# Multi-head attention with normalised queries and keys, joined with gated feed-forward

A Trainium2 kernel in raw Bass, and a series of changes to it. Each change is traced through the code, then its result is given.

The kernel handles 4 sequences of 1024 rows as 8 units of 512 rows; units 0 and 1 are prepared before the main loop in `first_ws` and `second_ws`, and each later unit is prepared inside the body of an earlier one. A body runs 32 steps: TensorE writes score groups into a three-slot PSUM ring, ScalarE takes their exponentials into the eight-slot `probs` ring, and TensorE weighs the values into `heads_o`. VectorE and GpSimd normalise and split queries and keys into three bf16 parts, which the sync queue stores to `q_rows` and `k_rows` and loads back into `q_ring` and `k_ring`. The `misc` PSUM bank carries the projection, preparation and feed-forward results; TensorE hands it over with `main.filled` and VectorE gives it back with `main.free`. All ordering between engines is by explicit semaphores, with `Jobs` computing the counts to wait for.

## The inputs

The reference program's inputs, by name, type and shape:

~~~text
L0_attn_x: float32 [4, 1024, 128]
L0_attn_Wqkv: float32 [384, 128]
L0_attn_bqkv: float32 [384]
L0_attn_Wproj: float32 [128, 128]
L0_attn_bproj: float32 [128]
L0_attn_qn_w: float32 [8]
L0_attn_kn_w: float32 [8]
L0_ffn_w_gate: int32 [384, 128]
L0_ffn_w_up: int32 [384, 128]
L0_ffn_w_down: int32 [128, 384]
~~~

## The kernel

This version passes the check below. Parts that the changes do not touch are left out, as marked.

~~~python
from contextlib import ExitStack
import concourse.bass as bass
from concourse import mybir
F32 = mybir.dt.float32
BF16 = mybir.dt.bfloat16
I32 = mybir.dt.int32
U32 = mybir.dt.uint32
ALU = mybir.AluOpType
ACT = mybir.ActivationFunctionType
AX_X = mybir.AxisListType.X
AX_XY = mybir.AxisListType.XY
P = 128
D = 128
H = 16
HD = D // H
HIDDEN = 384
HC = HIDDEN // P
B, S = 4, 1024
UNIT = 512
T = UNIT // P
UNITS = B * S // UNIT
QUADS = H // 4
KT = S // P
STEPS = QUADS * KT
GROUPS = 2 * STEPS
PARTS = 3
ROWS = PARTS * PARTS * HD
KROWS = ROWS + PARTS
SRING = 3
PRING = 8
VW = 32
BLOCKS = UNIT // VW
LN_EPS = 1e-5
RMS_EPS = 1e-6
W_SCALE = 1.0 / 127.0
SCORE_SCALE = HD ** -0.5
SAFE_BOUND = 60.0
RSQRT_MAGIC = 1597463007.0
POST_JOBS = [(2, "proj", 0)]
PREP_JOBS = [(7, "qkv", 0), (8, "qkv", 1), (9, "qkv", 2), (10, "qkv", 3)]
FFN_JOBS = [(4, "gate", 0), (5, "gate", 1), (6, "gate", 2), (12, "up", 0), (14, "up", 1), (16, "up", 2),
            (26, "down", 0)]
DOWN_STEPS = {20: 0, 22: 1, 24: 2, 26: 3}
X_T_STEP, K_T_STEP, K_SPLIT_STEP, Q_T_STEP, Q_SPLIT_STEP = 1, 17, 19, 21, 25
GENERAL_JOBS = [(0, "xT", 0)] + [(1 + t, "qkv", t) for t in range(T)] + [(5, "kT", 1), (6, "qT", 0)]
FIRST_JOBS = [(0, "xT", 0)] + [(1 + t, "qkv", t) for t in range(T)] + [(5, "qT", 0), (6, "kT", 1), (7, "down", 0), (8, "down", 1)]
SECOND_JOBS = GENERAL_JOBS
TANH_GATE_GROUP = 16
TANH_Y_GROUP = 60
LATE_TANH_GROUP = 8
LATE_G2_STEP = 6
X_STATS_STEPS = (26, 28, 29)
RMS_STEPS = {11: (0, 1), 12: (2,), 13: (3, 4)}
class Jobs:
    def __init__(self, jobs, before):
        self.order = [(name, arg) for _, name, arg in sorted(jobs)]
        self.steps = [step for step, _, _ in sorted(jobs)]
        self.before = before
    def free(self, name, arg=0):
        return self.before + self.order.index((name, arg))
    def filled(self, name, arg=0):
        return self.before + self.order.index((name, arg)) + 1
    def at(self, step):
        return [job for job, s in zip(self.order, self.steps) if s == step]
def jobs_of(post, prep, before):
    return Jobs(POST_JOBS * post + (PREP_JOBS + FFN_JOBS) * prep, before)
N_GENERAL, N_POST, N_FIRST = len(GENERAL_JOBS), len(POST_JOBS), len(FIRST_JOBS)
N_NEXT = len(PREP_JOBS) + len(FFN_JOBS)
LAST_JOBS = Jobs(POST_JOBS, N_FIRST + (UNITS - 2) * N_NEXT + (UNITS - 1) * N_POST)
def slot_of(g):
    return 1 if g == GROUPS - 1 else g % SRING
def last_user(g):
    slot = slot_of(g)
    return next(k for k in range(g - 1, g - 6, -1) if slot_of(k % GROUPS) == slot)
def attention_ffn(nc, x, WqkvT, bqkv, WprojT, bproj, qn_w, kn_w, w_gateT, w_upT, w_downT, out, force_general=False):
    with ExitStack() as ctx:
        def sb(name, shape, dt=F32):
            return ctx.enter_context(nc.sbuf_tensor(name, shape, dt))
        def sem(name):
            return ctx.enter_context(nc.semaphore(name))
        q_rows = nc.dram_tensor("q_rows", (UNITS, H, HD, PARTS, UNIT), BF16, kind="Internal").ap()
        k_rows = nc.dram_tensor("k_rows", (B, PARTS, HD, H, S), BF16, kind="Internal").ap()
        shifts = nc.dram_tensor("shifts", (UNITS, PARTS, H, UNIT), BF16, kind="Internal").ap()
        scores = ctx.enter_context(nc.psum_tensor("scores", [P, SRING, 2, 512], F32))
        heads_o = ctx.enter_context(nc.psum_tensor("heads_o", [P, UNIT], F32))
        misc = ctx.enter_context(nc.psum_tensor("misc", [P, 512], F32))
# ... lines 87 to 128 left out
        class Workspace:
            def __init__(self, tag, room, bank, n, parts=None):
                self.bank = bank
                self.xn = room(tag + "xn", [P, T, D])
                self.xT = room(tag + "xT", [P, UNIT])
                self.qk = room(tag + "qk", [P, T, 2 * D])
                self.sq = room(tag + "sq", [P, T, 2 * D])
                self.qkn = self.sq
                self.full = room(tag + "full", [P, UNIT])
                self.rest = room(tag + "rest", [P, UNIT])
                self.parts = room(tag + "parts", [P, 2, PARTS, UNIT], BF16) if parts is None else parts
                self.rs_t, self.rs_y = rs_t[:, n, :], rs_y[:, n, :]
# ... lines 141 to 169 left out
        def tile(name, shape, dt=F32):
            return sb(name, shape, dt)[:]
# ... lines 172 to 217 left out
        K_STORED = PARTS * 16
        Q_STORED = 16
        W_DMAS = 4
        FFN_DMAS = 5
        HEAD_DMAS = 2 * PARTS
        KQ_DMAS = 2 * PARTS + 1
        ENGINES = 5
        x_v = x.rearrange("b (t p) c -> p (b t) c", p=P)
        out_v = out.rearrange("b (u t p) c -> (b u) p t c", p=P, t=T)
        def need(engine, semaphore, value):
            if not isinstance(value, int) or value > 0:
                engine.wait_ge(semaphore, value)
        block = ctx.enter_context(nc.Block())
        def run_bodies(engine, body):
            before = N_FIRST
            body(0, jobs_of(0, 1, before), post=False, prep=True, first=True)
            before += N_NEXT
            step = N_NEXT + N_POST
            with engine.Fori(0, UNITS - 3) as k:
                body(k + 1, jobs_of(1, 1, k * step + before), post=True, prep=True, first=False)
            before += (UNITS - 3) * step
            with engine.Fori(0, 2) as k:
                body(k + UNITS - 2, jobs_of(1, 0, k * N_POST + before), post=True, prep=False, first=False)
        first_jobs, second_jobs = Jobs(FIRST_JOBS, 0), Jobs(SECOND_JOBS, 0)
        def general_path(engine, run):
            engine.wait_ge(bound_ready, 1)
            flag = engine.value_load(unsafe[0:1, 0:1], min_val=0, max_val=1)
            with engine.If(flag > 0):
                run()
                engine.wait_ge(g_over, ENGINES)
        @block.sync
        def _(sp):
            for u in range(UNITS):
                sp.dma_start(x_all[:, u * T:(u + 1) * T, :], x_v[:, u * T:(u + 1) * T, :]).then_inc(
                    x_first if u < 2 else x_rest, 16)
            sp.sem_inc(out_stored, 16)
            sp.wait_ge(zeros_set, 1)
            sp.dma_start(shifts.rearrange("u a h s -> (u a h s)").rearrange("(p f) -> p f", p=P),
                         zeros.bitcast(BF16)).then_inc(shifts_zero, 16)
            def store_k_part(c, u, ws, s):
                dst = k_rows[bass.ds(u // 2, 1), c, :, :, bass.ds(u % 2 * UNIT, UNIT)]
                sp.dma_start(dst.rearrange("b d h s -> h d (b s)"), ws.parts[:, 1, c, :]).then_inc(s.k_stored, 16)
            def store_k(u, p, ws, s):
                sp.wait_ge(s.k_split, p + 1)
                for c in range(PARTS):
                    store_k_part(c, u, ws, s)
            def store_q(u, p, ws, s):
                sp.wait_ge(s.q_split, p + 1)
                sp.dma_start(q_rows[bass.ds(u, 1)].rearrange("u h d r s -> (u h d) r s"), ws.parts[:, 0, :, :]
                             ).then_inc(s.q_stored, 16)
            def load_q(i, heads, slot, n, done):
                src = q_rows[bass.ds(i, 1), heads, :, :, :].rearrange("u h d r s -> (u d r) h s")
                for c in range(PARTS):
                    sp.dma_start(q_ring[c * PARTS * HD:(c + 1) * PARTS * HD, slot, 0:n, :], src).then_inc(done, 16)
            def load_k(i, heads, slot, n, done):
                src = k_rows[bass.ds(i // 2, 1), :, :, heads, :].rearrange("b c d h s -> (b c d) h s")
                for r in range(PARTS):
                    sp.dma_start(k_ring[r:ROWS:PARTS, slot, 0:n, :], src).then_inc(done, 16)
            def load_shifts(i, q, done):
                sp.dma_start(q_ring[ROWS:KROWS, q, :, :], shifts[bass.ds(i, 1), :, 4 * q:4 * q + 4, :].rearrange(
                    "u a h s -> (u a) h s")).then_inc(done, 16)
            def load_quads(i, quads, first=False):
                for q in quads:
                    if not first:
                        sp.wait_ge(probs_used, (i - 1) * STEPS + KT * (q + 1))
                    heads = slice(4 * q, 4 * q + 4)
                    load_k(i, heads, q, 4, kq_loaded[q])
                    load_q(i, heads, q, 4, kq_loaded[q])
                    load_shifts(i, q, kq_loaded[q])
            def store_out(i):
                sp.wait_ge(out_ready, i + 1)
                sp.dma_start(out_v[bass.ds(i, 1)].rearrange("a p t c -> p (a t) c"), joined_x[:]).then_inc(out_stored, 16)
            sp.wait_ge(shifts_zero, 16)
            def run_general():
                sp.sem_inc(general.k_stored, K_STORED)
                sp.sem_inc(general.q_stored, Q_STORED)
                sp.sem_inc(g_stored, PARTS * 16)
                with sp.Fori(0, UNITS) as u:
                    store_k(u, u, first_ws, general)
                    store_q(u, u, first_ws, general)
                sp.wait_ge(general.k_stored, (UNITS + 1) * K_STORED)
                sp.wait_ge(general.q_stored, (UNITS + 1) * Q_STORED)
                with sp.Fori(0, UNITS) as u:
                    with sp.Fori(0, H) as h:
                        n = u * H + h
                        load_k(u, bass.ds(h, 1), 0, 1, g_loaded)
                        load_q(u, bass.ds(h, 1), 0, 1, g_loaded)
                        sp.wait_ge(g_shift, n + 2)
                        dst = shifts[bass.ds(u, 1), :, bass.ds(h, 1), :].rearrange("u a h (t p) -> p (u a h) t", p=P)
                        for a in range(PARTS):
                            sp.dma_start(dst[:, a, :], shift_parts[:, a, :], allow_slow_non_contiguous=True
                                         ).then_inc(g_stored, 16)
                sp.wait_ge(g_stored, (UNITS * H + 1) * PARTS * 16)
                sp.drain().then_inc(g_over, 1)
            general_path(sp, run_general)
            sp.wait_ge(part_ready, 2)
            store_k_part(0, 1, second_ws, second)
            store_q(0, 0, first_ws, main)
            sp.wait_ge(part_ready, 3)
            store_k_part(0, 0, first_ws, main)
            sp.wait_ge(second.k_second, 1)
            store_k_part(1, 1, second_ws, second)
            sp.wait_ge(second.k_split, 1)
            store_k_part(2, 1, second_ws, second)
            sp.wait_ge(main.k_second, 1)
            store_k_part(1, 0, first_ws, main)
            sp.wait_ge(main.k_split, 1)
            store_k_part(2, 0, first_ws, main)
            sp.wait_ge(ones_set, 1)
            sp.wait_ge(main.q_stored, Q_STORED)
            load_q(0, slice(0, 4), 0, 4, kq_loaded[0])
            load_shifts(0, 0, kq_loaded[0])
            sp.wait_ge(second.k_stored, K_STORED)
            sp.wait_ge(main.k_stored, K_STORED)
            load_k(0, slice(0, 4), 0, 4, kq_loaded[0])
            load_quads(0, range(1, QUADS), first=True)
            store_q(1, 0, second_ws, second)
            def body(i, jobs, post, prep, first):
                if not first:
                    sp.wait_ge(main.k_stored, (i + 1) * K_STORED if prep else (UNITS - 1) * K_STORED)
                    sp.wait_ge(main.q_stored, i * Q_STORED)
                    load_quads(i, range(QUADS))
                if post:
                    store_out(i - 1)
                if prep:
                    store_k(i + 2, i + 1, first_ws, main)
                    store_q(i + 2, i + 1, first_ws, main)
                if first:
                    sp.wait_ge(second.q_stored, Q_STORED)
            run_bodies(sp, body)
            store_out(UNITS - 1)
            sp.wait_ge(out_stored, (UNITS + 1) * 16)
            sp.wait_ge(main.k_stored, (UNITS - 1) * K_STORED)
            sp.wait_ge(main.q_stored, (UNITS - 1) * Q_STORED)
        @block.gpsimd
        def _(pool):
            nc.gpsimd.memset(ident[:], 0.0).then_inc(ident_zero, 1)
            pool.wait_ge(ident_zero, 1)
            nc.gpsimd.affine_select(out=ident[:], in_=ident[:], compare_op=ALU.not_equal, fill=1.0, base=0,
                                    pattern=[[-1, P]], channel_multiplier=1).then_inc(ident_ready, 1)
            pool.wait_ge(ident_ready, 1)
            nc.gpsimd.memset(k_ring[64:KROWS, :, :, :].bitcast(U32), 0x3F803F80).then_inc(ring_set, 1)
            pool.wait_ge(ring_set, 1)
            nc.gpsimd.memset(v_ring[:], 0.0).then_inc(ring_set, 1)
            pool.wait_ge(ring_set, 2)
            nc.gpsimd.memset(v_ring[:, :, :, :, HD:HD + 1], 1.0).then_inc(ones_set, 1)
            pool.wait_ge(ffn_loaded, FFN_DMAS * 16)
            nc.gpsimd.tensor_scalar(w_ffn[:], w_int, W_SCALE, None, ALU.mult).then_inc(w_ready, 1)
            def square(jobs, ws, s):
                pool.wait_ge(s.free, jobs.filled("qkv", T - 1) + s.early)
                nc.gpsimd.tensor_tensor(ws.sq, ws.qk, ws.qk, ALU.mult).then_inc(s.sq_ready, 1)
            def norm(m, p, ws, s):
                pool.wait_ge(s.rms_ready, p + 1)
                some = slice(m * D, (m + 1) * D)
                heads = ws.qk[:, :, some].rearrange("p t (h d) -> p t h d", d=HD)
                r = ws.rs_y.rearrange("p (t h) -> p t h", t=T)[:, :, m * H:(m + 1) * H]
                nc.gpsimd.tensor_tensor(ws.qkn[:, :, some].rearrange("p t (h d) -> p t h d", d=HD), heads,
                                        r.unsqueeze(3).broadcast_to(heads.shape), ALU.mult).then_inc(s.qkn_ready, 1)
            def other_parts(n, m, ws, done):
                pool.wait_ge(part_ready, n + 1)
                nc.gpsimd.tensor_tensor(ws.rest, ws.full, ws.parts[:, m, 0, :], ALU.subtract)
                pool.drain()
                second_part = nc.gpsimd.tensor_copy(ws.parts[:, m, 1, :], ws.rest)
                if m == 1:
                    second_part.then_inc(second.k_second, 1)
                pool.drain()
                nc.gpsimd.tensor_tensor(ws.parts[:, m, 2, :], ws.rest, ws.parts[:, m, 1, :], ALU.subtract
                                        ).then_inc(done, 1)
            def load_v(i, first):
                for q in range(QUADS):
                    if not first:
                        pool.wait_ge(probs_used, (i - 1) * STEPS + KT * (q + 1))
                        pool.sem_inc(v_turns, 1)
                    for t in range(KT):
                        src = v_all[:, bass.ds(i // 2 * KT + t, 1), 4 * q * HD:4 * (q + 1) * HD]
                        move = nc.gpsimd.tensor_copy(v_ring[:, q, t, :, 0:HD],
                                                     src.rearrange("p t (h d) -> p (t h) d", d=HD))
                    move.then_inc(v_loaded[q], 1)
            def run_general():
                with pool.Fori(0, UNITS) as u:
                    square(Jobs(GENERAL_JOBS, u * N_GENERAL), first_ws, general)
                    norm(1, u, first_ws, general)
                    norm(0, u, first_ws, general)
                pool.drain().then_inc(g_over, 1)
            general_path(pool, run_general)
            pool.wait_ge(ones_set, 1)
            pool.wait_ge(main.free, first_jobs.filled("qkv", T - 1))
            pool.wait_ge(second.free, second_jobs.filled("qkv", T - 1))
            load_v(0, first=True)
            norm(0, 0, first_ws, main)
# ... lines 408 to 412 left out
            def body(i, jobs, post, prep, first):
                if not first:
                    load_v(i, first)
                if prep:
                    square(jobs, first_ws, main)
                    norm(1, i + 1, first_ws, main)
                    norm(0, i + 1, first_ws, main)
            run_bodies(pool, body)
        @block.tensor
        def _(pe):
            def transposed(bank, tiles):
                for t, tile in enumerate(tiles):
                    last = nc.tensor.transpose(bank[:, t * P:(t + 1) * P], tile, ident[:])
                return last
            def prep_job(name, arg, p, jobs, ws, s):
                halves = [job for job, _ in jobs.order if job in ("kT", "qT")]
                need(pe, s.free, jobs.free(name, arg) + s.early)
                if name == "xT":
                    pe.wait_ge(s.xn_ready, p + 1)
                    last = transposed(ws.bank, [ws.xn[:, t, :] for t in range(T)])
                elif name == "qkv":
                    last = nc.tensor.matmul(ws.bank[:, 0:3 * D], ws.xT[:, arg * P:(arg + 1) * P], wqkv[:],
                                            start=True, stop=True)
                else:
                    pe.wait_ge(s.qkn_ready, 2 * p + 1 + halves.index(name))
                    last = transposed(ws.bank, [ws.qkn[:, t, arg * D:(arg + 1) * D] for t in range(T)])
                last.then_inc(s.filled, 1)
            def ffn_job(name, arg, i, jobs):
                need(pe, main.free, jobs.free(name, arg))
                if (name, arg) == ("gate", 0):
                    pe.wait_ge(xT_ready, i + 1)
                w = w_ffn[:, 0 if name == "gate" else 1, arg * P:(arg + 1) * P]
                nc.tensor.matmul(misc_ap, w, first_ws.xT, start=True, stop=True).then_inc(main.filled, 1)
            def down(tiles, jobs, arg=0):
                if tiles[0] == 0:
                    pe.wait_ge(main.free, jobs.free("down", arg))
                for t in tiles:
                    for c in range(HC):
                        last = nc.tensor.matmul(misc[:, t * D:(t + 1) * D], gate[:, c, t * P:(t + 1) * P],
                                                w_ffn[:, 2, c * D:(c + 1) * D], start=c == 0, stop=c == HC - 1)
                if tiles[-1] == T - 1:
                    last.then_inc(main.filled, 1)
            def project(i, jobs):
                need(pe, main.free, jobs.free("proj"))
                pe.wait_ge(attn_ready, i)
                for t in range(T):
                    last = nc.tensor.matmul(misc[:, t * D:(t + 1) * D], attnT[:, t * P:(t + 1) * P], wproj[:],
                                            start=True, stop=True)
                last.then_inc(main.filled, 1)
            pe.wait_ge(ident_ready, 1)
            pe.wait_ge(w_loaded, W_DMAS * 16)
            def run_general():
                with pe.Fori(0, UNITS) as u:
# ... lines 466 to 468 left out
                with pe.Fori(0, UNITS * H) as n:
                    pe.wait_ge(g_loaded, (n + 1) * (HEAD_DMAS * 16))
                    for t in range(T):
                        if t < 2:
                            pe.wait_ge(g_shift, n + 1)
                        else:
                            pe.wait_ge(g_max, n * T + t - 1)
                        for half in range(2):
                            last = nc.tensor.matmul(scores[:, t % 2, half, :], q_ring[0:ROWS, 0, 0, t * P:(t + 1) * P],
                                                    k_ring[0:ROWS, 0, 0, half * 512:(half + 1) * 512],
                                                    start=True, stop=True)
                        last.then_inc(g_scores, 1)
                pe.drain().then_inc(g_over, 1)
            general_path(pe, run_general)
            def first_job(name, arg):
                prep_job(name, arg, 0, first_jobs, first_ws, main)
            def second_job(name, arg):
                prep_job(name, arg, 0, second_jobs, second_ws, second)
            def early_hidden(unit, which, banks):
                for c in range(HC):
                    last = nc.tensor.matmul(banks[c], w_ffn[:, which, c * P:(c + 1) * P],
                                            (first_ws, second_ws)[unit].xT, start=True, stop=True)
                last.then_inc(ffn_filled, 1)
            gates = [gate_banks[:, c, :] for c in range(HC)]
            first_job("xT", 0)
            second_job("xT", 0)
            for t in range(T):
                first_job("qkv", t)
                second_job("qkv", t)
            pe.wait_ge(w_ready, 1)
            early_hidden(0, 0, gates)
            early_hidden(0, 1, up_banks)
            first_job("qT", 0)
            second_job("kT", 1)
            first_job("kT", 1)
            pe.wait_ge(ffn_free, 1)
            early_hidden(1, 0, gates)
            second_job("qT", 0)
            pe.wait_ge(ffn_free, 2)
            down(range(T), first_jobs)
            early_hidden(1, 1, up_banks)
            pe.wait_ge(ffn_free, 4)
            down([0, 1], first_jobs, 1)
            def score_group(g, i, first):
                q, t, pair = g // (2 * KT), g // 2 % KT, g % 2
                if first and g == 0:
                    pe.wait_ge(second.free, N_GENERAL)
                if g % (2 * KT) == 0:
                    pe.wait_ge(kq_loaded[q], (i + 1) * (KQ_DMAS * 16))
                if not first or last_user(g) >= 0:
                    pe.wait_ge(probs_ready, i * GROUPS + last_user(g) + 1)
                for k in range(2):
                    j = 2 * pair + k
                    last = nc.tensor.matmul(scores[:, slot_of(g), k, :], k_ring[:, q, j, t * P:(t + 1) * P],
                                            q_ring[:, q, j, :], start=True, stop=True)
                last.then_inc(scores_ready, 1)
            def weigh_v(n, i):
                q, t = n // KT, n % KT
                if t == 0:
                    pe.wait_ge(v_loaded[q], i + 1)
                    need(pe, o_free, i * QUADS + q)
                pe.wait_ge(probs_ready, i * GROUPS + 2 * n + 2)
                for j in range(4):
                    last = nc.tensor.matmul(heads_o[j * VW:(j + 1) * VW, :], v_ring[:, q, t, j, :],
                                            probs[:, (2 * n + j // 2) % PRING, j % 2, :],
                                            start=t == 0, stop=t == KT - 1)
                last.then_inc(probs_used, 1)
            def body(i, jobs, post, prep, first):
                score_group(0, i, first)
                for n in range(STEPS):
                    score_group(2 * n + 1, i, first)
                    if not prep and n < STEPS - 1:
                        score_group(2 * n + 2, i, first)
                    if n > 0:
                        weigh_v(n - 1, i)
                    elif post:
                        weigh_v(STEPS - 1, i - 1)
                    if prep and n < STEPS - 1:
                        score_group(2 * n + 2, i, first)
                    for name, arg in jobs.at(n):
                        if (n, name, arg) in PREP_JOBS:
                            prep_job(name, arg, i + 1, jobs, first_ws, main)
                        elif name == "proj":
                            project(i, jobs)
                        elif name != "down":
                            ffn_job(name, arg, i, jobs)
                    if prep and n in DOWN_STEPS:
                        down([DOWN_STEPS[n]], jobs)
                    if first and n < 2:
                        down([2 + n], first_jobs, 1)
            run_bodies(pe, body)
            weigh_v(STEPS - 1, UNITS - 1)
            project(UNITS, LAST_JOBS)
        @block.scalar
        def _(act):
            act.dma_start(norm_rows[0:1, 0, :], qn_w[0:1, 0:HD]).then_inc(norm_loaded, 16)
            act.dma_start(norm_rows[0:1, 1, :], kn_w[0:1, 0:HD]).then_inc(norm_loaded, 16)
            act.dma_start(wqkv[:], WqkvT).then_inc(w_loaded, 16)
            act.dma_start(bqkv_b[:], bqkv.partition_broadcast(P)).then_inc(w_loaded, 16)
            act.dma_start(norm_w[:, 0:1], qn_w.rearrange("a p -> p a")).then_inc(w_loaded, 16)
            act.dma_start(norm_w[:, 1:2], kn_w.rearrange("a p -> p a")).then_inc(w_loaded, 16)
            act.dma_start(w_int[:, 0, :], w_gateT).then_inc(ffn_loaded, 16)
# ... lines 571 to 574 left out
            def run_general():
                act.drain().then_inc(g_over, 1)
            general_path(act, run_general)
            def square(jobs, ws, s):
                act.wait_ge(s.free, jobs.filled("qkv", T - 1))
                nc.scalar.activation(ws.sq, ws.qk, ACT.Square).then_inc(s.sq_ready, 1)
            def early_gate_tanh(unit):
                act.wait_ge(ffn_filled, 2 * unit + 1)
                need(act, ffn_free, 2 * unit)
                nc.scalar.activation(tanh_gate[:], gate_banks, ACT.Tanh, scale=0.5).then_inc(gate_tanh_done, 1)
            def gate_tanh(jobs):
                act.wait_ge(main.free, jobs.filled("gate", HC - 1))
                nc.scalar.activation(tanh_gate[:], gate[:], ACT.Tanh, scale=0.5).then_inc(gate_tanh_done, 1)
            def y_tanh(jobs, arg=0):
                act.wait_ge(main.free, jobs.filled("down", arg))
                nc.scalar.activation(tanh_y[:], y[:], ACT.Tanh, scale=0.5).then_inc(y_tanh_done, 1)
            def first_part(n, m, ws):
                act.wait_ge(full_ready, n + 1)
                nc.scalar.activation(ws.parts[:, m, 0, :], ws.full, ACT.Copy).then_inc(part_ready, 1)
            square(first_jobs, first_ws, main)
            square(second_jobs, second_ws, second)
# ... lines 596 to 600 left out
            y_tanh(first_jobs)
            act.wait_ge(second.q_split, 1)
            def body(i, jobs, post, prep, first):
                for g in range(GROUPS):
                    if g == TANH_GATE_GROUP and prep:
                        gate_tanh(jobs)
                    if g == LATE_TANH_GROUP and first:
                        y_tanh(first_jobs, 1)
                    if g == TANH_Y_GROUP and prep:
                        y_tanh(jobs)
                    act.wait_ge(scores_ready, i * GROUPS + g + 1)
                    if not first or g >= PRING:
                        act.wait_ge(probs_used, i * STEPS + (g - PRING) // 2 + 1)
                    nc.scalar.activation(probs[:, g % PRING, :, :], scores[:, slot_of(g), :, :], ACT.Exp,
                                         scale=SCORE_SCALE).then_inc(probs_ready, 1)
            run_bodies(act, body)
        @block.vector
        def _(dve):
# ... lines 619 to 634 left out
            def x_sums(tiles):
                for t in tiles:
                    nc.vector.bn_stats(stats[:, t, :], x_all[:, t, :])
                dve.drain()
                for t in tiles:
                    nc.vector.bn_aggr(mv[:, t, :], stats[:, t, :])
                dve.drain()
            def x_rsqrt(tiles):
                n = len(tiles)
                some = slice(tiles[0], tiles[0] + n)
                nc.vector.tensor_scalar(rs_x[:, 0, 0:n], mv[:, some, 1], LN_EPS, None, ALU.add)
                dve.drain()
                rsqrt(rs_x[:, 0, 0:n], ln_r[:, some], rs_t[:, 0, 0:n])
            def norm_x(u, ws, s):
                for t in range(T):
                    tile = bass.ds(u * T + t, 1)
                    last = nc.vector.tensor_scalar(ws.xn[:, t:t + 1, :], x_all[:, tile, :],
                                                   mv[:, tile, 0:1].rearrange("p a b -> p (a b)"), ln_r[:, tile],
                                                   ALU.subtract, ALU.mult)
                last.then_inc(s.xn_ready, 1)
            def sum_squares(p, ws, s):
                dve.wait_ge(s.sq_ready, p + 1)
                nc.vector.tensor_reduce(ws.rs_t, ws.sq.rearrange("p t (h d) -> p (t h) d", d=HD), AX_X, ALU.add)
                dve.drain()
            def rms(piece, p, s):
                x_, y_, t_ = rs_x[:, 0, :], rs_y[:, 0, :], rs_t[:, 0, :]
                if piece == 0:
                    sum_squares(p, first_ws, s)
                elif piece == 1:
                    nc.vector.tensor_scalar(x_, t_, 1.0 / HD, RMS_EPS, ALU.mult, ALU.add)
                    dve.drain()
                    rsqrt(x_, y_, t_, 0)
                else:
                    rsqrt(x_, y_, t_, piece - 1)
                    if piece == 4:
                        nc.vector.engine_nop().then_inc(s.rms_ready, 1)
            def transposed(out, tiles):
                for a in range(0, P, VW):
                    for b in range(0, P, VW):
                        nc.vector.transpose(out.rearrange("p (t s) -> p t s", t=T)[b:b + VW, :, a:a + VW],
                                            tiles[a:a + VW, :, b:b + VW])
            def transposed_x():
                transposed(first_ws.xT, first_ws.xn)
                dve.drain().then_inc(xT_ready, 1)
            def transposed_qk(m, p):
                dve.wait_ge(main.qkn_ready, 2 * p + 2 - m)
                transposed(first_ws.rest, first_ws.qkn[:, :, m * D:(m + 1) * D])
                dve.drain()
            def split_transposed(m, stored, count, done):
                ws = first_ws
                nc.vector.tensor_scalar(ws.full, ws.rest, norm_w[:, m:m + 1], None, ALU.mult)
                dve.drain()
                dve.wait_ge(stored, count)
                nc.vector.tensor_copy(ws.parts[:, m, 0, :], ws.full)
                dve.drain()
                other_parts(m, ws).then_inc(done, 1)
                dve.drain()
            def weighted(m, ws):
                return nc.vector.tensor_scalar(ws.full, ws.bank, norm_w[:, m:m + 1], None, ALU.mult)
            def other_parts(m, ws, early_k=False):
                nc.vector.tensor_tensor(ws.rest, ws.full, ws.parts[:, m, 0, :], ALU.subtract)
                dve.drain()
                second_part = nc.vector.tensor_copy(ws.parts[:, m, 1, :], ws.rest)
                if early_k:
                    second_part.then_inc(main.k_second, 1)
                dve.drain()
                return nc.vector.tensor_tensor(ws.parts[:, m, 2, :], ws.rest, ws.parts[:, m, 1, :], ALU.subtract)
            def split(m, ws, free, done):
                weighted(m, ws).then_inc(free, 1)
                dve.drain()
                nc.vector.tensor_copy(ws.parts[:, m, 0, :], ws.full)
                dve.drain()
                other_parts(m, ws).then_inc(done, 1)
            def prep_job(name, arg, u, p, jobs, ws, s):
                dve.wait_ge(s.filled, jobs.filled(name, arg))
                if name == "xT":
                    nc.vector.tensor_copy(ws.xT, ws.bank).then_inc(s.free, 1)
                elif name == "qkv":
                    nc.vector.tensor_tensor(ws.qk[:, arg, :], ws.bank[:, 0:2 * D], bqkv_b[:, 0:2 * D], ALU.add)
                    nc.vector.tensor_tensor(v_all[:, bass.ds(u * T + arg, 1), :],
                                            ws.bank[:, 2 * D:3 * D].unsqueeze(1),
                                            bqkv_b[:, 2 * D:3 * D].unsqueeze(1), ALU.add).then_inc(s.free, 1)
                elif name == "kT":
                    need(dve, s.k_stored, (p + s.early) * K_STORED)
                    split(arg, ws, s.free, s.k_split)
                else:
                    need(dve, s.q_stored, (p + s.early) * Q_STORED)
                    split(arg, ws, s.free, s.q_split)
            def ffn_job(name, arg, u, jobs):
                dve.wait_ge(main.filled, jobs.filled(name, arg))
                if name == "gate":
                    nc.vector.tensor_copy(gate[:, arg, :], misc_ap).then_inc(main.free, 1)
                elif name == "up":
                    dve.wait_ge(gate_tanh_done, u + 1)
                    nc.vector.scalar_tensor_tensor(tanh_gate[:, arg, :], tanh_gate[:, arg, :], 1.0, gate[:, arg, :],
                                                   ALU.add, ALU.mult)
                    dve.drain()
                    nc.vector.scalar_tensor_tensor(gate[:, arg, :], tanh_gate[:, arg, :], 0.5, misc_ap,
                                                   ALU.mult, ALU.mult).then_inc(main.free, 1)
                else:
                    nc.vector.tensor_copy(y[:], misc_ap).then_inc(main.free, 1)
            def early_gates(unit):
                dve.wait_ge(gate_tanh_done, unit + 1)
                nc.vector.scalar_tensor_tensor(tanh_gate[:], tanh_gate[:], 1.0, gate_banks, ALU.add, ALU.mult
                                               ).then_inc(ffn_free, 1)
                dve.drain()
            def early_ups(unit):
                dve.wait_ge(ffn_filled, 2 * unit + 2)
                for c in range(HC):
                    last = nc.vector.scalar_tensor_tensor(gate[:, c, :], tanh_gate[:, c, :], 0.5, up_banks[c],
                                                          ALU.mult, ALU.mult)
                last.then_inc(ffn_free, 1)
            def gate_of_y(u):
                dve.wait_ge(y_tanh_done, u + 1)
                tiles = [t[:].rearrange("p (t c) -> p t c", t=T) for t in (tanh_y, y)]
                nc.vector.scalar_tensor_tensor(g2_all[:, bass.ds(u * T, T), :], tiles[0], 1.0, tiles[1],
                                               ALU.add, ALU.mult)
                dve.drain()
# ... lines 753 to 763 left out
            def join(i, jobs):
# ... lines 765 to 767 left out
                nc.vector.tensor_tensor(joined_t, misc[:].rearrange("p (t c) -> p t c", t=T),
                                        bproj_b[:].unsqueeze(1).broadcast_to([P, T, D]), ALU.add
                                        ).then_inc(main.free, 1)
                dve.drain()
                nc.vector.scalar_tensor_tensor(joined_t, joined_t, 0.5, g2_all[:, tiles, :], ALU.mult, ALU.mult)
# ... lines 773 to 790 left out
            def run_general():
                dve.wait_ge(w_loaded, W_DMAS * 16)
                nc.vector.engine_nop().then_inc(general.free, 1)
                nc.vector.engine_nop().then_inc(g_shift, 1)
                dve.wait_ge(x_rest, (UNITS - 2) * 16)
# ... lines 796 to 823 left out
            def first_job(name, arg):
                prep_job(name, arg, 0, 0, first_jobs, first_ws, main)
            def second_job(name, arg):
                prep_job(name, arg, 1, 0, second_jobs, second_ws, second)
            def early_weighted(name, m, jobs, ws, s):
                dve.wait_ge(s.filled, jobs.filled(name, m))
                weighted(m, ws).then_inc(s.free, 1)
                dve.drain().then_inc(full_ready, 1)
            def early_parts(n, m, ws, done):
                dve.wait_ge(part_ready, n + 1)
                other_parts(m, ws, early_k=m == 1).then_inc(done, 1)
                dve.drain()
# ... lines 836 to 848 left out
            nc.vector.engine_nop().then_inc(main.rms_ready, 1)
            nc.vector.engine_nop().then_inc(second.rms_ready, 1)
            early_gates(0)
            early_weighted("qT", 0, first_jobs, first_ws, main)
            early_weighted("kT", 1, second_jobs, second_ws, second)
            early_parts(0, 0, first_ws, main.q_split)
            early_weighted("kT", 1, first_jobs, first_ws, main)
            early_ups(0)
            early_parts(2, 1, first_ws, main.k_split)
            early_gates(1)
            dve.wait_ge(second.k_split, 1)
            early_weighted("qT", 0, second_jobs, second_ws, second)
            ffn_job("down", 0, 0, first_jobs)
            early_ups(1)
            gate_of_y(0)
            dve.wait_ge(x_rest, (UNITS - 2) * 16)
            x_sums(range(2 * T, 3 * T))
            x_rsqrt(range(2 * T, 3 * T))
            ffn_job("down", 1, 1, first_jobs)
            def body(i, jobs, post, prep, first):
                for n in range(STEPS):
                    if n == 0 and post:
                        take_heads(QUADS - 1, i - 1)
                    if n == 0 and prep:
                        norm_x(i + 2, first_ws, main)
                        dve.drain()
                    if n and n % KT == 0:
                        if n == KT and first:
                            dve.wait_ge(second.k_stored, K_STORED)
                            dve.wait_ge(second.q_stored, Q_STORED)
                        take_heads(n // KT - 1, i)
                    for name, arg in jobs.at(n):
                        if (n, name, arg) in PREP_JOBS:
                            prep_job(name, arg, i + 2, i + 1, jobs, first_ws, main)
                        elif name == "proj":
                            join(i, jobs)
                        else:
                            ffn_job(name, arg, i + 2, jobs)
                    if prep and n == X_T_STEP:
                        transposed_x()
                    elif prep and n == K_T_STEP:
                        transposed_qk(1, i + 1)
                    elif prep and n == K_SPLIT_STEP:
                        split_transposed(1, main.k_stored, (i + 1) * K_STORED, main.k_split)
                    elif prep and n == Q_T_STEP:
                        transposed_qk(0, i + 1)
                    elif prep and n == Q_SPLIT_STEP:
                        split_transposed(0, main.q_stored, (i + 1) * Q_STORED, main.q_split)
                    if n in RMS_STEPS and prep:
                        for piece in RMS_STEPS[n]:
                            rms(piece, i + 1, main)
                    if first and n == LATE_G2_STEP:
                        gate_of_y(1)
                    if first and n in X_STATS_STEPS:
                        half = (UNITS - 3) * T // 2
                        if n == X_STATS_STEPS[0]:
                            x_sums(range(3 * T, 3 * T + half))
                        elif n == X_STATS_STEPS[1]:
                            x_sums(range(3 * T + half, UNITS * T))
                        else:
                            x_rsqrt(range(3 * T, UNITS * T))
                if prep:
                    gate_of_y(i + 2)
            run_bodies(dve, body)
            take_heads(QUADS - 1, UNITS - 1)
            join(UNITS, LAST_JOBS)
def kernel(**inputs):
# ... lines 916 to 919 left out
    laid_out = {
# ... lines 921 to 925 left out
        "qn_w": np.tile(np.asarray(inputs["L0_attn_qn_w"]), H)[None, :],
        "kn_w": np.tile(np.asarray(inputs["L0_attn_kn_w"]), H)[None, :],
# ... lines 928 to 933 left out
    for name, a in laid_out.items():
        a = np.ascontiguousarray(a)
        arrays[f"in_{name}"] = a
        args.append(nc.dram_tensor(f"in_{name}", a.shape, mybir.dt.from_np(a.dtype), kind="ExternalInput").ap())
    out = nc.dram_tensor("out_0", (B, S, D), F32, kind="ExternalOutput").ap()
# ... lines 939 to 942 left out
~~~

## The check

Each version is built for the chip and then run in the instruction-level simulator with its race detector on. The run must end, and the outputs must be finite and agree with the reference within bounds. A version can fail by a data race (a PSUM bank conflict among them), a semaphore race, a deadlock, NaN or inf, wrong values, a read of memory that it has not written, or a refusal by the build. The simulator fills memory that was never written with NaN and refuses most reads of bytes that still belong to an earlier tile.

## Change 1, to the kernel above

~~~diff
--- before.py
+++ after.py
@@ -489,6 +489,9 @@
                     last = nc.tensor.matmul(banks[c], w_ffn[:, which, c * P:(c + 1) * P],
                                             (first_ws, second_ws)[unit].xT, start=True, stop=True)
                 last.then_inc(ffn_filled, 1)
+            def keep_warm(n, bank):
+                for _ in range(n):
+                    nc.tensor.matmul(bank[:, 0:3 * D], ident[:], wqkv[:], start=True, stop=True)
             gates = [gate_banks[:, c, :] for c in range(HC)]
             first_job("xT", 0)
             second_job("xT", 0)
@@ -498,6 +501,8 @@
             pe.wait_ge(w_ready, 1)
             early_hidden(0, 0, gates)
             early_hidden(0, 1, up_banks)
+            pe.wait_ge(main.free, first_jobs.free("qT"))
+            keep_warm(7, misc_ap)
             first_job("qT", 0)
             second_job("kT", 1)
             first_job("kT", 1)
~~~

The change adds a helper, `keep_warm`, and issues seven extra matmuls of `ident` and `wqkv` into `misc_ap` before the first `qT` job, behind a wait on `main.free`. Two things are to be checked: whether the wait for `first_jobs.free("qT")` covers every read of the `qkv` results in `misc`, and whether the `qT` transposes replace all that `keep_warm` leaves there before `weighted` reads it.

`FIRST_JOBS` lists `xT`, four `qkv` jobs, then `qT`, so `first_jobs.free("qT")` is 5. VectorE's `prep_job` raises `s.free` once for the `xT` copy and once per `qkv` job. In a `qkv` job the increment sits on the second `tensor_tensor`, the one into `v_all`; the read into `ws.qk` stands before it in a strict-FIFO queue. At 5, all four pairs of reads are over. The five TensorE jobs behind this count are already issued, so the wait opens.

`keep_warm` writes `bank[:, 0:3 * D]`, columns 0 to 383, and raises no semaphore. `transposed` then writes `bank[:, t * P:(t + 1) * P]` for four tiles, columns 0 to 511. The last `qkv` matmul had left the same 384 columns written, so the transposes meet the same `has_written` bits. The Trainium skill's page "TensorE: Matmul & The Clock Gate" states that matmuls, transposes among them, complete in program order. The last transpose makes `main.filled` 6, which `early_weighted` awaits before `weighted` reads the bank.

Verdict: it passes the check.

Result: the version passed the check.

## Change 2, on top of change 1

~~~diff
--- before.py
+++ after.py
@@ -48,6 +48,7 @@
 TANH_GATE_GROUP = 16
 TANH_Y_GROUP = 60
 LATE_TANH_GROUP = 8
+LATE_Y_STEP = 2
 LATE_G2_STEP = 6
 X_STATS_STEPS = (26, 28, 29)
 RMS_STEPS = {11: (0, 1), 12: (2,), 13: (3, 4)}
@@ -502,7 +503,7 @@
             early_hidden(0, 0, gates)
             early_hidden(0, 1, up_banks)
             pe.wait_ge(main.free, first_jobs.free("qT"))
-            keep_warm(7, misc_ap)
+            keep_warm(6, misc_ap)
             first_job("qT", 0)
             second_job("kT", 1)
             first_job("kT", 1)
@@ -512,8 +513,10 @@
             pe.wait_ge(ffn_free, 2)
             down(range(T), first_jobs)
             early_hidden(1, 1, up_banks)
+            pe.wait_ge(ffn_free, 3)
+            keep_warm(3, gates[0])
             pe.wait_ge(ffn_free, 4)
-            down([0, 1], first_jobs, 1)
+            down([0], first_jobs, 1)
             def score_group(g, i, first):
                 q, t, pair = g // (2 * KT), g // 2 % KT, g % 2
                 if first and g == 0:
@@ -869,7 +872,6 @@
             dve.wait_ge(x_rest, (UNITS - 2) * 16)
             x_sums(range(2 * T, 3 * T))
             x_rsqrt(range(2 * T, 3 * T))
-            ffn_job("down", 1, 1, first_jobs)
             def body(i, jobs, post, prep, first):
                 for n in range(STEPS):
                     if n == 0 and post:
@@ -902,6 +904,8 @@
                     if n in RMS_STEPS and prep:
                         for piece in RMS_STEPS[n]:
                             rms(piece, i + 1, main)
+                    if first and n == LATE_Y_STEP:
+                        ffn_job("down", 1, 1, first_jobs)
                     if first and n == LATE_G2_STEP:
                         gate_of_y(1)
                     if first and n in X_STATS_STEPS:
~~~

The change cuts the warm-up matmuls into `misc_ap` from seven to six, adds three into `gates[0]`, cuts the early `down` call for the second unit to tile 0, and moves its copy to `LATE_Y_STEP`. Two things are to be checked: whether all readers of `gates[0]` are finished once `ffn_free` reaches 3, and whether the `down` calls write all four tiles of `misc` before `ffn_job("down", 1, 1, first_jobs)` copies them.

Two readers of `gate_banks` are ScalarE's `early_gate_tanh` and VectorE's `early_gates`. VectorE raises `ffn_free` in `early_gates(0)`, `early_ups(0)`, `early_gates(1)` and `early_ups(1)`, in that order. The third increment rides on the `scalar_tensor_tensor` that itself reads `gate_banks`, and `early_gates(1)` first waits for `gate_tanh_done` 2, both units' tanh. At 3 these readers are through, so `keep_warm(3, gates[0])` is safe.

Tile t of `misc` is `misc[:, t * D:(t + 1) * D]`. `down(range(T), first_jobs)` fills tiles 0 to 3 for unit 0. For unit 1 the calls are `down([0], first_jobs, 1)` and, under `if first and n < 2:`, `down([2 + n], first_jobs, 1)`: tiles 0, 2 and 3. Tile 3 meets `tiles[-1] == T - 1`, so `main.filled` still reaches 9 and the VectorE wait passes.

`nc.vector.tensor_copy(y[:], misc_ap)` then takes columns 128 to 255 with unit 0's tile 1 still in them. `gate_of_y(1)` builds `g2_all` from that, so rows 128 to 255 of the second unit are wrong.

Verdict: it gives wrong values.

Result: the version gave wrong values.

~~~text
output 0 (4, 1024, 128): relative error 2.186e-01 (under 2e-2 is asked for); farthest at (0, 721, 14): -257.2423095703125 for 0.20083920657634735
~~~

## Change 3, on top of change 1

~~~diff
--- before.py
+++ after.py
@@ -48,6 +48,7 @@
 TANH_GATE_GROUP = 16
 TANH_Y_GROUP = 60
 LATE_TANH_GROUP = 8
+LATE_Y_STEP = 2
 LATE_G2_STEP = 6
 X_STATS_STEPS = (26, 28, 29)
 RMS_STEPS = {11: (0, 1), 12: (2,), 13: (3, 4)}
@@ -491,7 +492,7 @@
                 last.then_inc(ffn_filled, 1)
             def keep_warm(n, bank):
                 for _ in range(n):
-                    nc.tensor.matmul(bank[:, 0:3 * D], ident[:], wqkv[:], start=True, stop=True)
+                    nc.tensor.matmul(bank, ident[:], first_ws.xT, start=True, stop=True)
             gates = [gate_banks[:, c, :] for c in range(HC)]
             first_job("xT", 0)
             second_job("xT", 0)
@@ -502,7 +503,7 @@
             early_hidden(0, 0, gates)
             early_hidden(0, 1, up_banks)
             pe.wait_ge(main.free, first_jobs.free("qT"))
-            keep_warm(7, misc_ap)
+            keep_warm(5, misc_ap)
             first_job("qT", 0)
             second_job("kT", 1)
             first_job("kT", 1)
@@ -512,8 +513,10 @@
             pe.wait_ge(ffn_free, 2)
             down(range(T), first_jobs)
             early_hidden(1, 1, up_banks)
+            pe.wait_ge(ffn_free, 3)
+            keep_warm(2, gates[0])
             pe.wait_ge(ffn_free, 4)
-            down([0, 1], first_jobs, 1)
+            down([0], first_jobs, 1)
             def score_group(g, i, first):
                 q, t, pair = g // (2 * KT), g // 2 % KT, g % 2
                 if first and g == 0:
@@ -559,8 +562,8 @@
                             ffn_job(name, arg, i, jobs)
                     if prep and n in DOWN_STEPS:
                         down([DOWN_STEPS[n]], jobs)
-                    if first and n < 2:
-                        down([2 + n], first_jobs, 1)
+                    if first and n < 3:
+                        down([1 + n], first_jobs, 1)
             run_bodies(pe, body)
             weigh_v(STEPS - 1, UNITS - 1)
             project(UNITS, LAST_JOBS)
@@ -869,7 +872,6 @@
             dve.wait_ge(x_rest, (UNITS - 2) * 16)
             x_sums(range(2 * T, 3 * T))
             x_rsqrt(range(2 * T, 3 * T))
-            ffn_job("down", 1, 1, first_jobs)
             def body(i, jobs, post, prep, first):
                 for n in range(STEPS):
                     if n == 0 and post:
@@ -902,6 +904,8 @@
                     if n in RMS_STEPS and prep:
                         for piece in RMS_STEPS[n]:
                             rms(piece, i + 1, main)
+                    if first and n == LATE_Y_STEP:
+                        ffn_job("down", 1, 1, first_jobs)
                     if first and n == LATE_G2_STEP:
                         gate_of_y(1)
                     if first and n in X_STATS_STEPS:
~~~

The change makes `keep_warm` stream `first_ws.xT`, adds two such matmuls into `gates[0]`, leaves three second-unit `down` tiles to the body, and moves their copy to `LATE_Y_STEP`. Two things are to be checked: whether `transposed_x` writes `first_ws.xT` only after `keep_warm` has read it, and whether `misc` holds all four `down` tiles when `ffn_job("down", 1, 1, first_jobs)` copies it.

VectorE runs `transposed_x` in its body at `X_T_STEP`, which is 1. The copy of `misc`, with its wait for `main.filled` 9, stood ahead of the body in the version it starts from; now it sits at `LATE_Y_STEP`, 2, behind `transposed_x`. The furthest TensorE event that VectorE has awaited by step 1 is therefore `ffn_filled` 4, in `early_ups(1)`. That increment belongs to `early_hidden(1, 1, up_banks)`. `keep_warm(2, gates[0])` is issued after it and raises nothing. Its two matmuls read `first_ws.xT`, and `transposed(first_ws.xT, first_ws.xn)` may write the buffer while they stream. Read and write are unordered.

For `misc`, `down([0], first_jobs, 1)` writes tile 0 and body steps 0, 1 and 2 write tiles 1, 2 and 3. Tile 3 raises `main.filled` to 9, which the copy awaits, so this place holds.

On a chip the mixed operand would spoil only warm-up products, since the readers of `gates[0]` finished at `ffn_free` 3; the race detector still rejects the unordered write to `first_ws.xT`.

Verdict: it fails with a data race.

Result: the version failed with a data race.

~~~text
RaceCondition: Single-core race (core 0)
WRITE(a_xT) without proper synchronization with prior op READ(a_xT) which is PE instruction #63, but this WRITE is only synchronized with PE instructions through #61.
Prior Instruction I-1135 :  PE Matmult out=[dt.float32@scores_set+512:[[3072, 128], [1, 512]]] in=[dt.float32@a_xT_set:[[512, 128], [1, 512]], dt.float32@ident_set:[[128, 128], [1, 128]]] start_tensor_calc=True stop_tensor_calc=True tile_size=(128, 128) tile_position=(0, 0) 
Current Instruction I-4218 : DVE StreamTranspose out=[dt.float32@a_xT_set:[[512, 32], [128, 4], [1, 32]]] in=[dt.float32@a_xn_set:[[512, 32], [128, 4], [1, 32]]] 
~~~

## Change 4, on top of change 1

~~~diff
--- before.py
+++ after.py
@@ -48,6 +48,7 @@
 TANH_GATE_GROUP = 16
 TANH_Y_GROUP = 60
 LATE_TANH_GROUP = 8
+LATE_Y_STEP = 2
 LATE_G2_STEP = 6
 X_STATS_STEPS = (26, 28, 29)
 RMS_STEPS = {11: (0, 1), 12: (2,), 13: (3, 4)}
@@ -310,19 +311,9 @@
                 sp.wait_ge(g_stored, (UNITS * H + 1) * PARTS * 16)
                 sp.drain().then_inc(g_over, 1)
             general_path(sp, run_general)
-            sp.wait_ge(part_ready, 2)
-            store_k_part(0, 1, second_ws, second)
             store_q(0, 0, first_ws, main)
-            sp.wait_ge(part_ready, 3)
-            store_k_part(0, 0, first_ws, main)
-            sp.wait_ge(second.k_second, 1)
-            store_k_part(1, 1, second_ws, second)
-            sp.wait_ge(second.k_split, 1)
-            store_k_part(2, 1, second_ws, second)
-            sp.wait_ge(main.k_second, 1)
-            store_k_part(1, 0, first_ws, main)
-            sp.wait_ge(main.k_split, 1)
-            store_k_part(2, 0, first_ws, main)
+            store_k(1, 0, second_ws, second)
+            store_k(0, 0, first_ws, main)
             sp.wait_ge(ones_set, 1)
             sp.wait_ge(main.q_stored, Q_STORED)
             load_q(0, slice(0, 4), 0, 4, kq_loaded[0])
@@ -377,9 +368,7 @@
                 pool.wait_ge(part_ready, n + 1)
                 nc.gpsimd.tensor_tensor(ws.rest, ws.full, ws.parts[:, m, 0, :], ALU.subtract)
                 pool.drain()
-                second_part = nc.gpsimd.tensor_copy(ws.parts[:, m, 1, :], ws.rest)
-                if m == 1:
-                    second_part.then_inc(second.k_second, 1)
+                nc.gpsimd.tensor_copy(ws.parts[:, m, 1, :], ws.rest)
                 pool.drain()
                 nc.gpsimd.tensor_tensor(ws.parts[:, m, 2, :], ws.rest, ws.parts[:, m, 1, :], ALU.subtract
                                         ).then_inc(done, 1)
@@ -502,7 +491,7 @@
             early_hidden(0, 0, gates)
             early_hidden(0, 1, up_banks)
             pe.wait_ge(main.free, first_jobs.free("qT"))
-            keep_warm(7, misc_ap)
+            keep_warm(6, misc_ap)
             first_job("qT", 0)
             second_job("kT", 1)
             first_job("kT", 1)
@@ -512,8 +501,10 @@
             pe.wait_ge(ffn_free, 2)
             down(range(T), first_jobs)
             early_hidden(1, 1, up_banks)
+            pe.wait_ge(ffn_free, 3)
+            keep_warm(3, gates[0])
             pe.wait_ge(ffn_free, 4)
-            down([0, 1], first_jobs, 1)
+            down([0], first_jobs, 1)
             def score_group(g, i, first):
                 q, t, pair = g // (2 * KT), g // 2 % KT, g % 2
                 if first and g == 0:
@@ -559,8 +550,8 @@
                             ffn_job(name, arg, i, jobs)
                     if prep and n in DOWN_STEPS:
                         down([DOWN_STEPS[n]], jobs)
-                    if first and n < 2:
-                        down([2 + n], first_jobs, 1)
+                    if first and n < 3:
+                        down([1 + n], first_jobs, 1)
             run_bodies(pe, body)
             weigh_v(STEPS - 1, UNITS - 1)
             project(UNITS, LAST_JOBS)
@@ -869,7 +860,6 @@
             dve.wait_ge(x_rest, (UNITS - 2) * 16)
             x_sums(range(2 * T, 3 * T))
             x_rsqrt(range(2 * T, 3 * T))
-            ffn_job("down", 1, 1, first_jobs)
             def body(i, jobs, post, prep, first):
                 for n in range(STEPS):
                     if n == 0 and post:
@@ -902,6 +892,8 @@
                     if n in RMS_STEPS and prep:
                         for piece in RMS_STEPS[n]:
                             rms(piece, i + 1, main)
+                    if first and n == LATE_Y_STEP:
+                        ffn_job("down", 1, 1, first_jobs)
                     if first and n == LATE_G2_STEP:
                         gate_of_y(1)
                     if first and n in X_STATS_STEPS:
~~~

The change replaces the early part-by-part K stores with whole `store_k` calls after `store_q`, adds warm-up matmuls into `gates[0]`, and moves second-unit `down` tiles and their copy into the body. Two things are to be checked: whether `second.k_split` and `main.k_split` each cover all three planes of `ws.parts`, and whether `misc` holds all four `down` tiles when `ffn_job("down", 1, 1, first_jobs)` copies it.

GpSimd's `other_parts` waits for `part_ready`, raised by ScalarE's write of plane 0. It copies plane 1, drains, and puts `.then_inc(done, 1)` on the write of plane 2. In the version it starts from, `second.k_split` already guarded the store of plane 2. For unit 0, `early_parts(2, 1, first_ws, main.k_split)` waits for `part_ready` 3, writes plane 1, drains, and raises `main.k_split` on plane 2. The Trainium skill's page "PSUM — Partial Sum Buffer" says a drain waits for the engine to go idle, so each count of 1 covers three planes. Each `store_k` then issues three DMAs of 16, the 48 of `K_STORED`.

`down([0], first_jobs, 1)` waits for `main.free` 8, after unit 0's copy to `y`. Body steps 0, 1 and 2 add tiles 1, 2 and 3, and tile 3 raises `main.filled` to 9. Matmuls complete in program order, so VectorE's wait for 9 at `LATE_Y_STEP` covers all four. TensorE needs at most `probs_ready` 4 to get there, and ScalarE supplies 8 before its `y_tanh` at group 8. `keep_warm(3, gates[0])` waits for `ffn_free` 3, which `early_gates(1)` raises on its own read of `gate_banks` after both units' tanh, and it still streams `wqkv`, so `transposed_x` gets no new reader of `first_ws.xT` to race with.

Verdict: it passes the check.

Result: the version passed the check.

## Change 5, on top of change 1

~~~diff
--- before.py
+++ after.py
@@ -48,6 +48,7 @@
 TANH_GATE_GROUP = 16
 TANH_Y_GROUP = 60
 LATE_TANH_GROUP = 8
+LATE_Y_STEP = 2
 LATE_G2_STEP = 6
 X_STATS_STEPS = (26, 28, 29)
 RMS_STEPS = {11: (0, 1), 12: (2,), 13: (3, 4)}
@@ -491,7 +492,7 @@
                 last.then_inc(ffn_filled, 1)
             def keep_warm(n, bank):
                 for _ in range(n):
-                    nc.tensor.matmul(bank[:, 0:3 * D], ident[:], wqkv[:], start=True, stop=True)
+                    nc.tensor.matmul(bank, ident[:], first_ws.xT, start=True, stop=True)
             gates = [gate_banks[:, c, :] for c in range(HC)]
             first_job("xT", 0)
             second_job("xT", 0)
@@ -502,7 +503,7 @@
             early_hidden(0, 0, gates)
             early_hidden(0, 1, up_banks)
             pe.wait_ge(main.free, first_jobs.free("qT"))
-            keep_warm(7, misc_ap)
+            keep_warm(6, misc_ap)
             first_job("qT", 0)
             second_job("kT", 1)
             first_job("kT", 1)
@@ -512,8 +513,10 @@
             pe.wait_ge(ffn_free, 2)
             down(range(T), first_jobs)
             early_hidden(1, 1, up_banks)
+            pe.wait_ge(ffn_free, 3)
+            keep_warm(3, gates[0])
             pe.wait_ge(ffn_free, 4)
-            down([0, 1], first_jobs, 1)
+            down([0], first_jobs, 1)
             def score_group(g, i, first):
                 q, t, pair = g // (2 * KT), g // 2 % KT, g % 2
                 if first and g == 0:
@@ -559,8 +562,8 @@
                             ffn_job(name, arg, i, jobs)
                     if prep and n in DOWN_STEPS:
                         down([DOWN_STEPS[n]], jobs)
-                    if first and n < 2:
-                        down([2 + n], first_jobs, 1)
+                    if first and n < 3:
+                        down([1 + n], first_jobs, 1)
             run_bodies(pe, body)
             weigh_v(STEPS - 1, UNITS - 1)
             project(UNITS, LAST_JOBS)
@@ -869,7 +872,6 @@
             dve.wait_ge(x_rest, (UNITS - 2) * 16)
             x_sums(range(2 * T, 3 * T))
             x_rsqrt(range(2 * T, 3 * T))
-            ffn_job("down", 1, 1, first_jobs)
             def body(i, jobs, post, prep, first):
                 for n in range(STEPS):
                     if n == 0 and post:
@@ -902,6 +904,8 @@
                     if n in RMS_STEPS and prep:
                         for piece in RMS_STEPS[n]:
                             rms(piece, i + 1, main)
+                    if first and n == LATE_Y_STEP:
+                        ffn_job("down", 1, 1, first_jobs)
                     if first and n == LATE_G2_STEP:
                         gate_of_y(1)
                     if first and n in X_STATS_STEPS:
~~~

The change makes `keep_warm` stream `first_ws.xT`, issues six such matmuls into `misc_ap` and three into `gates[0]`, and moves second-unit `down` tiles and their copy into the body. Two things are to be checked: whether `misc` holds all four `down` tiles when `ffn_job("down", 1, 1, first_jobs)` copies it, and whether the `keep_warm` reads of `first_ws.xT` are ordered before `transposed_x` overwrites it.

`down([0], first_jobs, 1)` writes tile 0 of `misc` after waiting for `main.free` 8, so unit 0's copy is over. In the body, `if first and n < 3:` adds `down([1 + n], first_jobs, 1)`, tiles 1, 2 and 3. Only tile 3 meets `tiles[-1] == T - 1`; it raises `main.filled` to 9, the value of `first_jobs.filled("down", 1)`. The copy at `LATE_Y_STEP` waits for 9, so all four tiles are there.

The six matmuls into `misc_ap` precede the `qT` transposes, whose increment `early_weighted` awaits. The three into `gates[0]` follow `early_hidden(1, 1, up_banks)`, which carries the fourth `ffn_filled` increment; they raise nothing themselves. VectorE awaits that fourth count in `early_ups(1)`, then reaches `transposed_x` at step 1. The next count awaited by VectorE that would cover the three, `main.filled` 9, is awaited only at step 2. So `transposed_x` may overwrite `first_ws.xT` while `keep_warm` reads it: a data race.

On a chip this would spoil only discarded warm-up products, the readers of `gates[0]` being done at `ffn_free` 3; the race detector rejects the missing order.

Verdict: it fails with a data race.

Result: the version failed with a data race.

~~~text
RaceCondition: Single-core race (core 0)
WRITE(a_xT) without proper synchronization with prior op READ(a_xT) which is PE instruction #65, but this WRITE is only synchronized with PE instructions through #62.
Prior Instruction I-1137 :  PE Matmult out=[dt.float32@scores_set+512:[[3072, 128], [1, 512]]] in=[dt.float32@a_xT_set:[[512, 128], [1, 512]], dt.float32@ident_set:[[128, 128], [1, 128]]] start_tensor_calc=True stop_tensor_calc=True tile_size=(128, 128) tile_position=(0, 0) 
Current Instruction I-4220 : DVE StreamTranspose out=[dt.float32@a_xT_set:[[512, 32], [128, 4], [1, 32]]] in=[dt.float32@a_xn_set:[[512, 32], [128, 4], [1, 32]]] 
~~~

## Change 6, on top of change 1

~~~diff
--- before.py
+++ after.py
@@ -48,6 +48,7 @@
 TANH_GATE_GROUP = 16
 TANH_Y_GROUP = 60
 LATE_TANH_GROUP = 8
+LATE_Y_STEP = 2
 LATE_G2_STEP = 6
 X_STATS_STEPS = (26, 28, 29)
 RMS_STEPS = {11: (0, 1), 12: (2,), 13: (3, 4)}
@@ -491,7 +492,7 @@
                 last.then_inc(ffn_filled, 1)
             def keep_warm(n, bank):
                 for _ in range(n):
-                    nc.tensor.matmul(bank[:, 0:3 * D], ident[:], wqkv[:], start=True, stop=True)
+                    nc.tensor.matmul(bank, ident[:], first_ws.xT, start=True, stop=True)
             gates = [gate_banks[:, c, :] for c in range(HC)]
             first_job("xT", 0)
             second_job("xT", 0)
@@ -512,8 +513,10 @@
             pe.wait_ge(ffn_free, 2)
             down(range(T), first_jobs)
             early_hidden(1, 1, up_banks)
+            pe.wait_ge(ffn_free, 3)
+            keep_warm(2, gates[0])
             pe.wait_ge(ffn_free, 4)
-            down([0, 1], first_jobs, 1)
+            down([0], first_jobs, 1)
             def score_group(g, i, first):
                 q, t, pair = g // (2 * KT), g // 2 % KT, g % 2
                 if first and g == 0:
@@ -559,8 +562,8 @@
                             ffn_job(name, arg, i, jobs)
                     if prep and n in DOWN_STEPS:
                         down([DOWN_STEPS[n]], jobs)
-                    if first and n < 2:
-                        down([2 + n], first_jobs, 1)
+                    if first and n < 3:
+                        down([1 + n], first_jobs, 1)
             run_bodies(pe, body)
             weigh_v(STEPS - 1, UNITS - 1)
             project(UNITS, LAST_JOBS)
@@ -869,7 +872,6 @@
             dve.wait_ge(x_rest, (UNITS - 2) * 16)
             x_sums(range(2 * T, 3 * T))
             x_rsqrt(range(2 * T, 3 * T))
-            ffn_job("down", 1, 1, first_jobs)
             def body(i, jobs, post, prep, first):
                 for n in range(STEPS):
                     if n == 0 and post:
@@ -902,6 +904,8 @@
                     if n in RMS_STEPS and prep:
                         for piece in RMS_STEPS[n]:
                             rms(piece, i + 1, main)
+                    if first and n == LATE_Y_STEP:
+                        ffn_job("down", 1, 1, first_jobs)
                     if first and n == LATE_G2_STEP:
                         gate_of_y(1)
                     if first and n in X_STATS_STEPS:
~~~

The change keeps seven warm-up matmuls into `misc_ap` but streams `first_ws.xT` through them, adds two into `gates[0]`, and moves second-unit `down` tiles and their copy into the body. Two things are to be checked: whether a semaphore orders the `keep_warm` reads of `first_ws.xT` before the writes of `transposed_x`, and whether `y_tanh(first_jobs, 1)` and the `down` copy at `LATE_Y_STEP` can proceed without deadlock.

`keep_warm` reads `first_ws.xT` in two batches. The seven matmuls into `misc_ap` stand before the `qT` transposes, and `early_weighted` awaits the `main.filled` count of those. The two into `gates[0]` stand after `early_hidden(1, 1, up_banks)`, whose last matmul makes `ffn_filled` 4, and before `down([0], first_jobs, 1)`, which raises nothing because its last tile is 0. VectorE awaits `ffn_filled` 4 in `early_ups(1)` and calls `transposed_x` at step 1; its wait for `main.filled` 9 has moved to step 2. No semaphore puts the last two reads before the write of `first_ws.xT`, so they race.

`y_tanh(first_jobs, 1)` stands before ScalarE's group 8 and waits for `main.free` 9, from VectorE's copy. The copy waits for `main.filled` 9, from `down([3], first_jobs, 1)` at step 2. Up to there TensorE asks for at most `probs_ready` 4, and groups 0 to 7 give 8, so nothing deadlocks.

The raced reads feed only warm-up products that a chip would discard, but the race detector rejects the unordered access.

Verdict: it fails with a data race.

Result: the version failed with a data race.

~~~text
RaceCondition: Single-core race (core 0)
WRITE(a_xT) without proper synchronization with prior op READ(a_xT) which is PE instruction #65, but this WRITE is only synchronized with PE instructions through #63.
Prior Instruction I-1137 :  PE Matmult out=[dt.float32@scores_set+512:[[3072, 128], [1, 512]]] in=[dt.float32@a_xT_set:[[512, 128], [1, 512]], dt.float32@ident_set:[[128, 128], [1, 128]]] start_tensor_calc=True stop_tensor_calc=True tile_size=(128, 128) tile_position=(0, 0) 
Current Instruction I-4220 : DVE StreamTranspose out=[dt.float32@a_xT_set:[[512, 32], [128, 4], [1, 32]]] in=[dt.float32@a_xn_set:[[512, 32], [128, 4], [1, 32]]] 
~~~
